# A change to a kernel

A Trainium2 kernel in Tile. Each change is traced through the code before it is run; then its result is given, and at the end why.

## The inputs

From the reference program:

~~~python
kernel_name = 'mk_seq_preln_d2_jaxref_r8_1abd85'
~~~

The reference program's inputs, by name, type and shape:

~~~text
L0_attn_z: float32 [2, 1024, 128]
L0_attn_wq: float32 [128, 64]
L0_attn_wk: float32 [128, 64]
L0_attn_wv: float32 [128, 64]
L0_attn_fcq_w: float32 [64, 1024]
L0_attn_fcq_b: float32 [1024]
L0_attn_fck_w: float32 [64, 1024]
L0_attn_fck_b: float32 [1024]
L0_attn_fcv_w: float32 [64, 1024]
L0_attn_fcv_b: float32 [1024]
L0_attn_fco_w: float32 [1024, 128]
L0_attn_fco_b: float32 [128]
L0_ffn_router_w: float32 [8, 128]
L0_ffn_up_proj: float32 [8, 128, 256]
L0_ffn_down_proj: float32 [8, 128, 128]
L1_attn_W_kv_down: float32 [128, 128]
L1_attn_W_k_up: float32 [128, 128]
L1_attn_W_v_up: float32 [128, 128]
L1_attn_W_q: float32 [128, 128]
L1_attn_W_q_rope: float32 [128, 32]
L1_attn_W_k_rope: float32 [128, 32]
L1_attn_W_o: float32 [128, 128]
L1_ffn_Wr1: float32 [128, 32]
L1_ffn_br1: float32 [32]
L1_ffn_Wr2: float32 [32, 8]
L1_ffn_br2: float32 [8]
L1_ffn_Ws1: float32 [128, 512]
L1_ffn_bs1: float32 [512]
L1_ffn_Ws2: float32 [512, 128]
L1_ffn_bs2: float32 [128]
L1_ffn_We1: float32 [8, 128, 512]
L1_ffn_be1: float32 [8, 512]
L1_ffn_We2: float32 [8, 512, 128]
L1_ffn_be2: float32 [8, 128]
~~~

## The kernel

This version passes the check below. Parts that the changes do not touch are left out, as marked.

~~~python
import math
from contextlib import ExitStack
from itertools import chain
import concourse.bass as bass
import concourse.tile as tile
from concourse import mybir
from concourse.bass_types import dram_disjoint_views
from concourse._compat import with_exitstack
from concourse.masks import make_identity
F32 = mybir.dt.float32
I32 = mybir.dt.int32
U32 = mybir.dt.uint32
AF = mybir.ActivationFunctionType
ALU = mybir.AluOpType
AX = mybir.AxisListType
ET = mybir.EngineType
P = 128
C = 128
NB = 2
T = 1024
NT = T // P
QB = 512
NQB = T // QB
TPB = QB // P
EPS = 1e-5
NEG = -1e30
H0, D0 = 16, 64
H1, D1, DR = 16, 8, 32
NE = 8
NI = 4
def sorted_tiles(nt):
    return (2 * nt * 128 - NE) // 128 + NE
NS = sorted_tiles(NT)
AHEAD = 7
UP_AHEAD = 3
def bc(ap, shape):
    return ap.to_broadcast(list(shape))
@with_exitstack
def two_layers(ctx, tc, a, out):
    nc = tc.nc
    const = ctx.enter_context(tc.tile_pool(name="const", bufs=1))
    psum = {}
    def enter_psum(stack, ns, nt, na):
        for k, bufs in (("s", ns), ("t", nt), ("a", na)):
            psum[k] = stack.enter_context(tc.tile_pool(name=f"ps{k}", bufs=bufs, space=bass.MemoryType.PSUM))
    small = ctx.enter_context(tc.tile_pool(name="small", bufs=4))
    def wide():
        return psum["s"].tile([P, 2 * QB], F32, tag="s", name="ps_s")
    def bank():
        return psum["t"].tile([P, QB], F32, tag="t", name="ps_t")
    def acc_bank():
        return psum["a"].tile([P, QB], F32, tag="a", name="ps_a")
    def load(pool, name, shape, src, eng):
        t = pool.tile(list(shape), F32, tag=name, name=name)
        eng.dma_start(out=t if len(src.shape) == 2 else t.rearrange("p (a b) -> p a b", b=src.shape[-1])
                      if len(shape) == 2 else t, in_=src)
        return t
    xs = []
    for b in range(NB):
        xb = const.tile([P, NT, C], F32, tag=f"x{b}", name=f"x{b}")
# ... lines 61 to 64 left out
    ident = const.tile([P, P], F32, tag="ident", name="ident")
    make_identity(nc, ident)
    ones_row = const.tile([1, P], F32, tag="ones_row", name="ones_row")
    nc.vector.memset(ones_row, 1.0)
    eps_col = const.tile([P, 1], F32, tag="eps_col", name="eps_col")
    nc.vector.memset(eps_col, EPS)
    neg_half = const.tile([P, 1], F32, tag="neg_half", name="neg_half")
    nc.vector.memset(neg_half, -0.5)
    late0 = ctx.enter_context(ExitStack())
    f0w = late0.enter_context(tc.tile_pool(name="f0w", bufs=1, side="right"))
    enter_psum(ctx, 2, 3, 1)
    def root(r, v, gap=1):
        n = r.shape[1]
        w, z = [small.tile([P, NT], F32, tag=f"rt{k}", name=f"rt{k}", bufs=1)[:, :n] for k in range(2)]
        nc.vector.tensor_scalar(w, v, EPS, None, ALU.add)
        nc.gpsimd.tensor_tensor(r, w, bc(neg_half, [P, n]), ALU.pow)
        for _ in range(gap):
            yield
        nc.vector.tensor_tensor(z, r, r, ALU.mult)
        nc.vector.tensor_tensor(z, z, w, ALU.mult)
        nc.vector.tensor_scalar(z, z, -0.5, 1.5, ALU.mult, ALU.add)
        nc.vector.tensor_tensor(r, r, z, ALU.mult)
    def shift(mv, rstd):
        nm = small.tile([P, NT], F32, tag="shift", name="shift", bufs=2)[:, :rstd.shape[1]]
        nc.vector.scalar_tensor_tensor(nm, mv[:, :, 0], -1.0, rstd, ALU.mult, ALU.mult)
        return nm
    def layernorm_steps(b, pool, got, bufs=2, tag="lnT", first=False, gap=1):
        xb = xs[b]
        stats = small.tile([P, NT, 6], F32, tag="bnst", name="bnst", bufs=2)
        mv = small.tile([P, NT, 2], F32, tag="bnmv", name="bnmv", bufs=2)
# ... lines 95 to 99 left out
        rstd = small.tile([P, NT], F32, tag="rstd", name="rstd", bufs=2)
        if first:
            nc.scalar.activation(rstd, mv[:, :, 1], AF.Sqrt, bias=eps_col)
            nc.vector.reciprocal(rstd, rstd)
        else:
            yield from root(rstd, mv[:, :, 1], gap)
            nm = shift(mv, rstd)
            yield
        lnT = pool.tile([C, T], F32, tag=tag, name=tag, bufs=bufs)
        got.append(lnT)
        ys = []
        for n in range(NT // 2 + 1):
# ... lines 112 to 116 left out
            if n < NT // 2:
                for t in (2 * n, 2 * n + 1):
                    y = small.tile([P, C], F32, tag="lny", name="lny", bufs=4)
                    if first:
                        nc.vector.tensor_scalar(y, xb[:, t, :], mv[:, t, 0:1], rstd[:, t:t + 1],
                                                ALU.subtract, ALU.mult)
                    else:
                        nc.scalar.activation(y, xb[:, t, :], AF.Identity, bias=nm[:, t:t + 1], scale=rstd[:, t:t + 1])
                    ys.append(y)
                yield
    def picks(lg, nt, softmax_of_top, hots, gates):
        shape = [P, nt, NE]
        rank = rank3[:, :nt, :]
        def t3(tag):
            return small.tile([P, NT, NE], F32, tag=tag, name=tag, bufs=1)[:, :nt, :]
        def t2(tag):
            return small.tile([P, NT, 1], F32, tag=tag, name=tag, bufs=1)[:, :nt, :]
# ... lines 134 to 142 left out
        def pick(values, tag, hot):
            m, r = t2(f"r_m{tag}"), t2(f"r_k{tag}")
            eq = t3("r_eq")
            nc.vector.tensor_reduce(m[:, :, 0], values, AX.X, ALU.max)
            nc.vector.tensor_tensor(eq, values, bc(m, shape), ALU.is_equal)
            nc.vector.tensor_tensor(eq, eq, rank, ALU.mult)
            nc.vector.tensor_reduce(r[:, :, 0], eq, AX.X, ALU.max)
            nc.vector.tensor_tensor(hot, eq, bc(r, shape), ALU.is_equal)
            return m
        m1 = pick(pr, "1", hots[0])
        yield
        rest = t3("r_rest")
        nc.vector.scalar_tensor_tensor(rest, hots[0], -2.0, pr, ALU.mult, ALU.add)
        m2 = pick(rest, "2", hots[1])
        yield
        den = t2("r_den")
        g1, g2 = gates
        if softmax_of_top:
# ... lines 161 to 164 left out
            nc.vector.tensor_tensor(g2, g2, g1, ALU.mult)
        else:
            nc.vector.tensor_tensor(den, m1, m2, ALU.add)
            nc.vector.reciprocal(den, den)
            nc.vector.tensor_tensor(g1, m1, den, ALU.mult)
            nc.vector.tensor_tensor(g2, m2, den, ALU.mult)
    def gates0(b, got):
# ... lines 172 to 174 left out
        lg = small.tile([P, NT, NE], F32, tag="r_lg", name="r_lg", bufs=1)
        nc.vector.tensor_copy(lg, ps[:, :NT * NE].rearrange("p (t e) -> p t e", e=NE))
        yield
        hot1, hot2 = [small.tile([P, NT, NE], F32, tag=f"r_h{k}", name=f"r_h{k}", bufs=1) for k in (1, 2)]
        g1, g2 = [small.tile([P, NT, 1], F32, tag=f"r_g{k}", name=f"r_g{k}", bufs=1) for k in (1, 2)]
        yield from picks(lg, NT, False, [hot1, hot2], [g1, g2])
        shape = [P, NT, NE]
        gate = small.tile(shape, F32, tag="gate0", name="gate0", bufs=NB)
# ... lines 183 to 186 left out
    def route0(b, pool, tag, bufs, got, gap):
        yield from layernorm_steps(b, pool, got, bufs, tag, gap=gap)
        yield
        yield from gates0(b, got)
# ... lines 191 to 219 left out
    def places(hots, got):
# ... lines 221 to 223 left out
        hot = small.tile([P, NT, NE], F32, tag="s_hot", name="s_hot", bufs=1)[:, :nt, :]
        nc.vector.tensor_tensor(hot, hots[:, 0], hots[:, 1], ALU.add)
        below = f1.tile([P, QB], F32, tag="r1", name="below")[:, :P]
# ... lines 227 to 233 left out
        both = small.tile([P, 2, NT, NE], F32, tag="s_pos", name="s_pos", bufs=1)[:, :, :nt, :]
# ... lines 235 to 242 left out
        wide_e = small.tile(square, F32, tag="s_sq", name="s_sq", bufs=1)
        tiles = small.tile([P, NE], F32, tag="s_tl", name="s_tl", bufs=1)
        upto = small.tile([P, 1, NE], F32, tag="s_up", name="s_up", bufs=1)
# ... lines 246 to 249 left out
        base = small.tile([P, 1, NE], F32, tag="s_bs", name="s_bs", bufs=1)
# ... lines 251 to 253 left out
        rows = small.tile([P, 2 * NT], F32, tag="s_rw", name="s_rw", bufs=1)[:, :2 * nt].rearrange("p (k t) -> p k t", k=2)
# ... lines 255 to 257 left out
        ge = small.tile([1, NS, NE], F32, tag="s_ge", name="s_ge", bufs=1)[:, :ns, :]
        ef = small.tile([1, NS], F32, tag="s_ef", name="s_ef", bufs=1)[:, :ns]
        ei = small.tile([1, NS], I32, tag="s_ei", name="s_ei", bufs=2)[:, :ns]
# ... lines 261 to 264 left out
    def tokens_of(rows, gates, got):
# ... lines 266 to 269 left out
        ge = f1.tile([P, QB], F32, tag="r1", name="ge")[:, :n * (ns + 1)].rearrange("p (n s) -> p n s", n=n)
        nc.vector.tensor_tensor(ge, bc(rows.unsqueeze(2), [P, n, ns + 1]),
                                bc(steps128[:, :, :ns + 1], [P, n, ns + 1]), ALU.is_ge)
        low = small.tile([P, 2 * NT], F32, tag="s_lo", name="s_lo", bufs=1)[:, :n]
# ... lines 274 to 276 left out
        tile_hot = a1.tile([P, 2 * QB], F32, tag="hs", name="hot")[:, :2 * n * ns].rearrange("p (n o s) -> p n o s", n=n, o=2)
# ... lines 278 to 284 left out
        place_hot = f1.tile([P, 2 * NT, P], F32, tag="place_hot", name="place_hot")
# ... lines 286 to 290 left out
        at = bank()
# ... lines 292 to 294 left out
        atT = f1.tile([P, QB], F32, tag="r1", name="atT")[:2 * ns, :P]
        nc.scalar.copy(atT, at[:2 * ns, :P])
        yield
        at = bank()
        nc.tensor.transpose(at[:, :2 * ns], atT, ident[:2 * ns, :2 * ns])
        gate = small.tile([P, NS], F32, tag="s_gt", name="s_gt", bufs=NB)[:, :ns]
        nc.scalar.copy(gate, at[:, ns:2 * ns])
        row = at[:, :ns]
        idx = small.tile([P, NS], F32, tag="s_ix", name="s_ix", bufs=2)[:, :ns]
        nc.vector.scalar_tensor_tensor(idx, row, 0.0, nobody[:, :ns], ALU.is_equal, ALU.mult)
        to = small.tile([P, NS], U32, tag="s_to", name="s_to", bufs=NB)[:, :ns]
        nc.vector.scalar_tensor_tensor(to, row, -1.0, idx, ALU.add, ALU.add)
        idx = small.tile([P, NS], F32, tag="s_ix", name="s_ix", bufs=2)[:, :ns]
        nc.vector.tensor_scalar(idx, row, float(T), -float(T), ALU.is_gt, ALU.mult)
        nc.vector.scalar_tensor_tensor(idx, row, -1.0, idx, ALU.add, ALU.add)
        token = small.tile([P, NS], U32, tag="s_id", name="s_id", bufs=NB)[:, :ns]
        nc.vector.tensor_scalar(token, idx, 0.0, None, ALU.max)
        got += [token, to, gate]
    zero = const.tile([P, 1], F32, tag="zero", name="zero")
    nc.gpsimd.memset(zero, 0.0)
    routed0 = {0: [], 1: []}
    with ExitStack() as st:
        w0 = st.enter_context(tc.tile_pool(name="w0", bufs=1))
        a0 = st.enter_context(tc.tile_pool(name="a0", bufs=1))
        dr = st.enter_context(tc.tile_pool(name="dr0", bufs=2, space=bass.MemoryType.DRAM))
        NP = H0 // 2
        wqk = load(w0, "wqk", [C, 2 * D0], a["wqk"], nc.scalar)
        wv = load(w0, "wv", [C, D0], a["wv"], nc.scalar)
        fcqk = w0.tile([P, H0 * D0], F32, tag="fcqk", name="fcqk")
# ... lines 324 to 330 left out
        scaled_bq = w0.tile([P, NP], F32, tag="scaled_bq", name="scaled_bq")
# ... lines 332 to 334 left out
        steps128 = const.tile([P, 1, NS + 1], F32, tag="steps128", name="steps128")
        before = const.tile([P, NE, NE], F32, tag="before", name="before")
        nth = const.tile([1, NS], F32, tag="nth", name="nth")
# ... lines 338 to 345 left out
        def latents(b):
# ... lines 347 to 349 left out
            zqk = a0.tile([P, T], F32, tag="zqk", name="zqk", bufs=2)
            zv = a0.tile([P, NT, D0], F32, tag="zv", name="zv", bufs=2)
# ... lines 352 to 363 left out
        def output_weights():
            fcvT = w0.tile([P, NP, D0], F32, tag="fcvT", name="fcvT")
# ... lines 366 to 379 left out
        def output_bias():
            ps = bank()
            for j in range(NP):
                nc.tensor.matmul(ps[:1, :C], bias["v"][:, j:j + 1], fco[:, j, :],
                                 start=(j == 0), stop=(j == NP - 1))
            row = w0.tile([1, C], F32, tag="obrow", name="obrow")
            nc.vector.tensor_tensor(row, ps[:1, :C], fco_b, ALU.add)
            ps = bank()
            nc.tensor.matmul(ps[:, :C], ones_row, row, start=True, stop=True)
            full = w0.tile([P, C], F32, tag="obias", name="obias")
            nc.vector.tensor_copy(full, ps[:, :C])
            return full
        pairs = {}
        def project_qk(b, pr, n):
            if n == 0:
                qk = a0.tile([P, 2, T], F32, tag="qk", name="qk", bufs=2)
                pairs[b, pr] = qk
            qk = pairs[b, pr]
            z, cols = lat[b][0], slice(n * QB, (n + 1) * QB)
            got = [acc_bank(), bank()]
            for h in range(2):
                rows = slice(h * D0, (h + 1) * D0)
                nc.tensor.matmul(got[h], fcqk[rows, pr * P:(pr + 1) * P], z[rows, cols], start=True, stop=True)
            for h, (scale, add) in enumerate(((1.0 / math.sqrt(D0), scaled_bq), (1.0, bias["k"]))):
                nc.scalar.activation(qk[:, h, cols], got[h], AF.Identity, bias=add[:, pr:pr + 1], scale=scale)
        units = [(b, pr, qt) for b in range(NB) for pr in range(NP) for qt in range(NT)]
        N = len(units)
        probs, probsT, sums, recips, accs, aoTs = {}, {}, {}, {}, {}, {}
        def scores(i):
            b, pr, qt = units[i]
            qk = pairs[b, pr]
            s = [wide(), wide()]
            for n in range(2):
                for h in range(2):
                    rows = slice(h * D0, (h + 1) * D0)
                    nc.tensor.matmul(s[h][:, n * QB:(n + 1) * QB], qk[rows, 0, qt * P:(qt + 1) * P],
                                     qk[rows, 1, n * QB:(n + 1) * QB], start=True, stop=True)
            return s
        def maximum(s):
            nmx = small.tile([P, 1], F32, tag="nmx", name="nmx", bufs=4)
            p = a0.tile([P, T], F32, tag="p", name="p", bufs=4)
            nc.vector.tensor_tensor_reduce(p, s, bc(zero, [P, T]), -1.0, 3e38, ALU.add, ALU.min, nmx)
            return p, nmx
        def exponentials(i, moved):
            b, pr, qt = units[i]
            if qt == 0:
                sums[b, pr] = small.tile([P, 2, NT], F32, tag="ssum0", name="ssum0", bufs=3)
            ssum = sums[b, pr]
            probs[i] = []
            for h, (p, nmx) in enumerate(moved):
                nc.scalar.activation(p, p, AF.Exp, bias=nmx, scale=-1.0, accum_out=ssum[:, h, qt:qt + 1])
                probs[i].append(p)
        def reciprocals(key):
            rs = small.tile([P, 2, NT], F32, tag="rs0", name="rs0", bufs=2)
            nc.vector.reciprocal(rs, sums.pop(key))
            return rs
        def scale(key, rs):
# ... lines 437 to 439 left out
            rows = small.tile([2 * NT, P], F32, tag="rsT0", name="rsT0", bufs=2)
            nc.scalar.copy(rows, ps[:2 * NT, :P])
            r = a0.tile([P, T], F32, tag="recip", name="recip", bufs=2)
            flat = dr.tile([2, T], F32, tag="flat", name="flat")
# ... lines 444 to 448 left out
        def fill(i, h):
            ps = [bank(), bank()]
            for k in range(NT):
                for r in range(2):
                    rows = slice(r * 64, (r + 1) * 64)
                    nc.tensor.transpose(ps[r][:, k * 64:(k + 1) * 64], probs[i][h][rows, k * P:(k + 1) * P],
                                        ident[rows, rows])
            return ps
        def evict(i, h, ps, copy):
            for r in range(2):
                copy(probsT[i][h][:, :, r * 64:(r + 1) * 64], ps[r].rearrange("p (j q) -> p j q", q=64))
        def values(i):
# ... lines 461 to 471 left out
            if qt % TPB == TPB - 1:
                if (pr, qt) == (0, TPB - 1):
                    aoTs[b] = a0.tile([P, NP, T], F32, tag="aoT", name="aoT", bufs=2)
                nb = qt // TPB
                nc.vector.tensor_copy(aoTs[b][:, pr, nb * QB:(nb + 1) * QB], acc)
        def project_out(b, t0, nt, js):
            ps = bank()
            for q in range(nt):
                t = t0 + q
                for j in js:
                    nc.tensor.matmul(ps[:, q * C:(q + 1) * C], aoTs[b][:, j, t * P:(t + 1) * P], wout[:, j, :],
                                     start=(j == js[0]), stop=(j == js[-1]))
            xv = xs[b][:, t0:t0 + nt, :].rearrange("p t c -> p (t c)")
            nc.vector.tensor_tensor(xv, ps[:, :nt * C], xv, ALU.add)
        with tc.manual_schedule(engines={ET.PE, ET.DVE, ET.Activation}):
# ... lines 487 to 491 left out
            wout = w0.tile([P, NP, C], F32, tag="wout", name="wout")
            extra = [latents(1), output_weights()]
            routing = route0(0, f0w, "lnT", 1, routed0[0], 1)
            temp = [lambda: a0.tile([P, T], F32, tag="pT", name="h0", bufs=6)[:, :QB],
                    lambda: a0.tile([P, T], F32, tag="p", name="o0", bufs=4)[:, :QB]]
            experts = experts0(0, routed0[0], temp)
            for i in range(N + 3):
                s = scores(i) if i < N else None
                if 1 <= i <= N:
                    probsT[i - 1] = [a0.tile([P, NT, P], F32, tag="pT", name="pT", bufs=6) for _ in range(2)]
                    evict(i - 1, 0, fill(i - 1, 0), nc.scalar.copy)
                if i < N:
                    exponentials(i, [maximum(s[0]), maximum(s[1])])
                done = units[i - 2][:2] if i >= NT and i % NT == 1 else None
                if done:
                    rs = reciprocals(done)
# ... lines 508 to 512 left out
                if i >= N:
                    if i == N + 1:
                        scale(done, rs)
                        for t0 in (0, TPB):
                            project_out(NB - 1, t0, TPB, range(NP - 1))
                    experts(i < N + 2)
                    continue
                b, pr, qt = units[i]
                after = (b, pr + 1) if pr + 1 < NP else (b + 1, 0)
                if after[0] < NB and qt in (1, 5):
                    project_qk(*after, qt // TPB)
# ... lines 524 to 538 left out
    w1 = ctx.enter_context(tc.tile_pool(name="w1", bufs=1))
    wkv = load(w1, "wkv", [C, C], a["w_kv_down"], nc.sync)
    wqk1 = {}
    for k in "qk":
        w = w1.tile([C, 3, 2, 64], F32, tag=f"w{k}1", name=f"w{k}1")
# ... lines 544 to 551 left out
    wo1 = w1.tile([H1 * D1, 2, C], F32, tag="wo1", name="wo1")
# ... lines 553 to 555 left out
    cosT = w1.tile([P, T], F32, tag="cosT", name="cosT")
    sinT = w1.tile([P, T], F32, tag="sinT", name="sinT")
    hmask = w1.tile([P, 4], F32, tag="hmask", name="hmask")
# ... lines 559 to 566 left out
    cmask = w1.tile([P, T], F32, tag="cmask", name="cmask")
    nc.gpsimd.memset(cmask[:, :T - P], 0.0)
    nc.sync.dma_start(out=cmask[:, T - P:], in_=a["c_causal"])
    a1 = ctx.enter_context(tc.tile_pool(name="a1", bufs=1))
    vx = a1.tile([P, NT, 4, 104], F32, tag="vx", name="vx")
    nc.gpsimd.memset(vx, 0.0)
    qTs, kTs, ckvs, qms = {}, {}, {}, {}
    def prepare(b):
        got = []
        yield from layernorm_steps(b, a1, got, 1, gap=1 if b else 5)
        lnT = got[0]
        def latents():
            ckvs[b] = a1.tile([C, T], F32, tag="ckv", name="ckv")
            for n in range(NQB):
                yield
                cols = slice(n * QB, (n + 1) * QB)
                ps = bank()
                nc.tensor.matmul(ps, wkv, lnT[:, cols], start=True, stop=True)
                nc.scalar.copy(ckvs[b][:, cols], ps)
        def rotated(k, src, scale, keep, bufs):
            w = wqk1[k].rearrange("c m o d -> c m (o d)")
            keep[b] = o = [a1.tile([P, T], F32, tag=f"{k}{g}", name=f"{k}{g}", bufs=bufs) for g in range(2)]
            for n in range(NQB):
                cols = slice(n * QB, (n + 1) * QB)
                rot = a1.tile([P, QB], F32, tag="rot", name="rot", bufs=2)
# ... lines 592 to 598 left out
        def queries():
            yield from rotated("q", lnT, 1.0 / math.sqrt(D1 + DR), qTs, 1)
# ... lines 601 to 606 left out
    def mask_queries(b, qt):
        qm = a1.tile([P, 8, P], F32, tag="qm", name="qm", bufs=2)
        for g in range(2):
            nc.gpsimd.tensor_tensor(qm[:, g * 4:(g + 1) * 4, :],
                                    bc(qTs[b][g][:, qt * P:(qt + 1) * P].unsqueeze(1), [P, 4, P]),
                                    bc(hmask.unsqueeze(2), [P, 4, P]), ALU.mult)
        qms[b, qt] = qm
    def spread_values(b):
        for n in range(NQB):
            ps = bank()
            for q in range(TPB):
                t = n * TPB + q
                nc.tensor.matmul(ps[:, q * P:(q + 1) * P], ckvs[b][:, t * P:(t + 1) * P], wv1,
                                 start=True, stop=True)
            for h in range(4):
                nc.vector.tensor_copy(vx[:, n * TPB:(n + 1) * TPB, :, h * 32:h * 32 + D1],
                                      ps.rearrange("p (t g h d) -> p t g h d", t=TPB, g=4, d=D1)[:, :, :, h, :])
    with tc.manual_schedule(engines={ET.PE, ET.DVE, ET.Activation, ET.Pool}):
        temp[:] = [lambda: a1.tile([P, 2 * T], F32, tag="pT", name="h0", bufs=2)[:, :QB],
                   lambda: a1.tile([P, 2 * T], F32, tag="p", name="o0", bufs=2)[:, :QB]]
        routing = route0(1, a1, "k0", 2, routed0[1], 5)
        while experts():
            for _ in range(2):
                next(routing, None)
        for _ in routing:
            pass
        steps = prepare(0)
        left = 0
        experts = experts0(1, routed0[1], temp)
        experts()
        while experts():
            for _ in range(2):
                left += next(steps, 1) is None
        for _ in steps:
# ... lines 641 to 644 left out
    w2 = ctx.enter_context(tc.tile_pool(name="w2", bufs=1, side="right"))
# ... lines 646 to 650 left out
    bs1h = w2.tile([P, NI], F32, tag="bs1h", name="bs1h")
# ... lines 652 to 657 left out
    f1 = ctx.enter_context(tc.tile_pool(name="f1", bufs=1, side="right"))
    dr1 = ctx.enter_context(tc.tile_pool(name="dr1", bufs=1, space=bass.MemoryType.DRAM))
    normed, results, views = [], [], []
    for b in range(NB):
        normed.append(dr1.tile([T, C], F32, tag="normed", name="normed", bufs=NB))
        results.append(nc.dram_tensor(f"results{b}", (2 * T + NS * P, C), F32).ap())
        views.append(dram_disjoint_views(results[b], NS))
    upper = load(w2, "upper", [P, P], a["c_causal"], nc.gpsimd)
    ones = w2.tile([P, P], F32, tag="ones", name="ones")
    nc.gpsimd.memset(ones, 1.0)
    number = w2.tile([P, 2, NT], F32, tag="number", name="number")
    nc.gpsimd.iota(number, [[T, 2], [P, NT]], base=1, channel_multiplier=1, allow_small_or_imprecise_dtypes=True)
    place = w2.tile([P, P], F32, tag="place", name="place")
    nc.gpsimd.iota(place, [[1, P]], base=0, channel_multiplier=0, allow_small_or_imprecise_dtypes=True)
    nobody = w2.tile([P, NS], F32, tag="nobody", name="nobody")
    nc.gpsimd.iota(nobody, [[P, NS]], base=2 * T + 1, channel_multiplier=1, allow_small_or_imprecise_dtypes=True)
    ys, norms, hots, gains, rows_of, tiles_of = {}, {}, {}, {}, {}, {}
    def route1(b, t0, nt, tag_y, tag_n):
        if t0 == 0:
            y = a1.tile([P, T], F32, tag=tag_y, name="y1", bufs=1 if tag_y == "ckv" else 2)
            ys[b] = y.rearrange("p (t c) -> p t c", c=C)
            norms[b] = a1.tile([C, T], F32, tag=tag_n, name="lnT1", bufs=1 if tag_n == "lnT" else 2)
            gains[b] = small.tile([P, 2, NT], F32, tag="s_g", name="s_g", bufs=NB)
            hots[b] = small.tile([P, 2, NT, NE], F32, tag="s_h", name="s_h", bufs=NB)
        y, lnT = ys[b], norms[b]
        tiles = slice(t0, t0 + nt)
        cols = slice(t0 * P, (t0 + nt) * P)
        n = nt * P
        mv = small.tile([P, NT, 2], F32, tag="bnmv", name="bnmv", bufs=2)
        stats = small.tile([P, NT, 6], F32, tag="bnst", name="bnst", bufs=2)
        for t in range(t0, t0 + nt):
            nc.vector.bn_stats(stats[:, t, :], xs[b][:, t, :])
            nc.vector.bn_aggr(mv[:, t, :], stats[:, t, :])
        yield
        rstd = small.tile([P, NT], F32, tag="rstd", name="rstd", bufs=2)[:, tiles]
        yield from root(rstd, mv[:, tiles, 1], 2 if nt == 1 else 1)
        nm = shift(mv[:, tiles], rstd)
        for q in range(nt):
            nc.scalar.activation(y[:, t0 + q, :], xs[b][:, t0 + q, :], AF.Identity, bias=nm[:, q:q + 1],
                                 scale=rstd[:, q:q + 1])
        yield
        ps = bank()
        for q in range(nt):
            t = t0 + q
            nc.tensor.transpose(ps[:, q * P:(q + 1) * P], y[:, t, :], ident)
        nc.scalar.copy(lnT[:, cols], ps[:, :n])
        if nt > 1:
            nc.sync.dma_start(out=normed[b][t0 * P:(t0 + nt) * P, :].rearrange("(t p) c -> p t c", p=P),
                              in_=y[:, tiles, :])
        nc.gpsimd.tensor_tensor(xs[b][:, tiles, :], xs[b][:, tiles, :], bc(bs2.unsqueeze(1), [P, nt, C]), ALU.add)
        yield
        r1 = f1.tile([P, QB], F32, tag="r1", name="r1")
        nc.vector.memset(r1[32:33, :n], 1.0)
        ps = bank()
        nc.tensor.matmul(ps[:32, :n], wr1, lnT[:, cols], start=True, stop=True)
        nc.vector.tensor_scalar(r1[:32, :n], ps[:32, :n], br1, 0.0, ALU.add, ALU.max)
        yield
        ps = bank()
        for q in range(nt):
            nc.tensor.matmul(ps[:, q * NE:(q + 1) * NE], r1[:33, q * P:(q + 1) * P], wr2, start=True, stop=True)
        logits = small.tile([P, NT, NE], F32, tag="r_lg", name="r_lg", bufs=1)[:, :nt, :]
        nc.vector.tensor_copy(logits, ps[:, :nt * NE].rearrange("p (t e) -> p t e", e=NE))
        yield from picks(logits, nt, True, [hots[b][:, k, tiles, :] for k in range(2)],
                         [gains[b][:, k, tiles].unsqueeze(2) for k in range(2)])
        yield
    def send1(b, nt):
        got = []
        yield from places(hots[b][:, :, :nt], got)
        rows, tiles_of[b] = got
        yield
        got = []
        yield from tokens_of(rows, gains[b][:, :, :nt], got)
        rows_of[b] = got
        yield
    def biased1(ps, bias):
        h = f1.tile([P, NI * P], F32, tag="h1", name="h1", bufs=3)
        nc.vector.tensor_tensor(h.rearrange("p (f t) -> p f t", f=NI), ps.rearrange("p (f t) -> p f t", f=NI),
                                bc(bias.unsqueeze(2), [P, NI, P]), ALU.add)
        th = f1.tile([P, NI * P], F32, tag="th1", name="th1", bufs=1)
        nc.scalar.activation(th, h, AF.Tanh, scale=0.5)
        return h, th
    def hidden1(h, th):
        nc.vector.scalar_tensor_tensor(h, th, 1.0, h, ALU.add, ALU.mult)
        return h
    def expert_weights(e):
        w = f1.tile([C, NI * P], F32, tag="we1", name="we1", bufs=UP_AHEAD + 1)
        nc.sync.dma_start(out=w, in_=a["we1"][bass.ds(e, 1)].rearrange("e c d -> (e c) d"))
        return w
    def experts1(b, nt, early):
# ... lines 747 to 749 left out
        def fetch(s):
            if s < ns:
                got[s] = f1.tile([P, C], F32, tag="back", name="back", bufs=AHEAD + 1)
                nc.gpsimd.indirect_dma_start(
                    out=got[s], out_offset=None, in_=normed[b][:nt * P, :],
                    in_offset=bass.IndirectOffsetOnAxis(ap=token[:, s:s + 1], axis=0))
        def numbers(s0):
            n = min(TPB, ns - s0)
            _, v = nc.values_load_multi_w_load_instructions(
                tiles_of[b][:, s0:s0 + n], engines={ET.SP, ET.PE, ET.DVE}, min_val=0, max_val=NE - 1,
                skip_runtime_bounds_check_because="a count that is limited to NE - 1")
            for s in range(s0, s0 + n):
                vals[s] = v[s - s0]
        def first(s):
            if s < ns:
                if s % TPB == 0:
                    numbers(s)
                up[s] = expert_weights(vals[s])
        for s in range(AHEAD):
            fetch(s)
            if (s + 1) % early == 0:
# ... lines 771 to 773 left out
        for i in range(-1, ns + 3):
            yield
            fetch(i + AHEAD + 1)
            if i >= 3:
                j = i - 3
# ... lines 779 to 792 left out
            if 2 <= i <= ns + 1:
                j = i - 2
                for f in range(NI):
                    nc.tensor.matmul(ps[:, :C], h[j][:, f * P:(f + 1) * P],
                                     we2[:, bass.ds((vals[j] * NI + f) * C, C)],
                                     start=(f == 0), stop=(f == NI - 1))
            for q in range(0 if i < 0 else i + 2, min(i + 3, ns)):
                nc.tensor.transpose(ps[:, (2 + q % 2) * C:(3 + q % 2) * C], got.pop(q), ident)
            if 2 <= i <= ns + 1:
                o[j] = f1.tile([P, C], F32, tag="o1", name="o1", bufs=6)
                nc.vector.scalar_tensor_tensor(o[j], ps[:, :C], 0.5, be2[:, bass.ds(vals[j] * C, C)],
                                               ALU.mult, ALU.add)
            for q in range(0 if i < 0 else i + 2, min(i + 3, ns)):
                xT[q] = f1.tile([C, P], F32, tag="xT1", name="xT1", bufs=3)
                nc.scalar.copy(xT[q], ps[:, (2 + q % 2) * C:(3 + q % 2) * C])
    def all_experts1(b, t):
        gate = small.tile([P, 2, NE], F32, tag="gate1", name="gate1", bufs=1)
# ... lines 810 to 814 left out
        for i in range(NE + 3):
# ... lines 816 to 828 left out
            if 2 <= i <= NE + 1:
# ... lines 830 to 834 left out
                o[e] = f1.tile([P, C], F32, tag="o1", name="o1", bufs=6)
                nc.vector.scalar_tensor_tensor(o[e], ps[:, :C], 0.5, be2[:, e * C:(e + 1) * C], ALU.mult, ALU.add)
            yield
    def store(b, t0, nt):
        rows = slice(t0 * P, (t0 + nt) * P)
        nc.sync.dma_start(out=out[b, rows, :].rearrange("(t p) c -> p t c", p=P), in_=xs[b][:, t0:t0 + nt, :])
    def combine1(b, nt, wait):
        for _ in range(wait):
            yield
        z = a1.tile([P, 2, NT, C], F32, tag="pT", name="z", bufs=2)
        groups = [(t0, min(TPB, nt - t0)) for t0 in range(0, nt, TPB)]
        for t0, n in groups:
            for k in range(2):
                rows = k * T + t0 * P
                nc.sync.dma_start(out=z[:, k, t0:t0 + n], in_=results[b][rows:rows + n * P, :].rearrange("(t p) c -> p t c", p=P))
        for _ in range(4):
            yield
        for t0, n in groups:
            yield
            xv = xs[b][:, t0:t0 + n, :]
            for k in range(2):
                nc.vector.tensor_tensor(xv, z[:, k, t0:t0 + n], xv, ALU.add)
            store(b, t0, n)
    def shared1(b, n):
        cols = slice(n * QB, (n + 1) * QB)
        xv = xs[b][:, n * TPB:(n + 1) * TPB, :].rearrange("p t c -> p (t c)")
        begun = None
        def end():
            h, th = begun
            nc.vector.scalar_tensor_tensor(h, th, 1.0, h, ALU.add, ALU.mult)
        for i2 in range(NI // 2):
            hs = a1.tile([P, 2 * QB], F32, tag="hs", name="hs").rearrange("p (i n) -> p i n", i=2)
            for i in (0, 1):
                if i:
                    end()
                f = 2 * i2 + i
                x, h = bank(), hs[:, i, :]
                nc.tensor.matmul(x, ws1[:, f * P:(f + 1) * P], norms[b][:, cols], start=True, stop=True)
                nc.scalar.activation(h, x, AF.Identity, bias=bs1[:, f:f + 1])
                th = a1.tile([P, QB], F32, tag="rot", name="ths", bufs=2)
                nc.scalar.activation(th, x, AF.Tanh, bias=bs1h[:, f:f + 1], scale=0.5)
                begun = h, th
                yield
            end()
            yield
            ps = bank()
            for q in range(TPB):
                for i in (0, 1):
                    nc.tensor.matmul(ps[:, q * C:(q + 1) * C], hs[:, i, q * P:(q + 1) * P], ws2[:, 2 * i2 + i, :],
                                     start=(i == 0), stop=(i == 1))
            nc.vector.scalar_tensor_tensor(xv, ps, 0.5, xv, ALU.mult, ALU.add)
            yield
    with ExitStack():
        units = [(b, qt, pr) for b in range(NB) for qt in range(NT) for pr in range(8)]
        N = len(units)
        probs, probsT, sums, recips, accs, outs = {}, {}, {}, {}, {}, {}
        def short(i):
            return i < N and units[i][1] < TPB
        def scores(i):
            b, qt, pr = units[i]
            nk = (qt + 1) * P
            if short(i):
                both = wide()
                s = [both[:, h * QB:(h + 1) * QB] for h in range(2)]
            else:
                s = [wide(), wide()]
            for n in range((nk + QB - 1) // QB):
                w = min(QB, nk - n * QB)
                for h in range(2):
                    rows = slice(h * 64, h * 64 + 64)
                    nc.tensor.matmul(s[h][:, n * QB:n * QB + w], qms[b, qt][rows, pr, :],
                                     kTs[b][pr // 4][rows, n * QB:n * QB + w], start=True, stop=True)
            return s
        def maximum(i, s, to):
            nk = (units[i][1] + 1) * P
            nmx = small.tile([P, 1], F32, tag="nmx", name="nmx", bufs=4)
            nc.vector.tensor_tensor_reduce(to[:, :nk], s[:, :nk], cmask[:, T - nk:], -1.0, 3e38,
                                           ALU.add, ALU.min, nmx)
            return nmx
        def maxima(i, s):
            if short(i):
                return s, [maximum(i, s[h], s[h]) for h in range(2)]
            p = a1.tile([P, 2, T], F32, tag="p", name="p", bufs=2)
            return [p[:, h, :] for h in range(2)], [maximum(i, s[h], p[:, h, :]) for h in range(2)], p
        def exponentials(i, s, nmx, p=None):
            b, qt, pr = units[i]
            nk = (qt + 1) * P
            if pr == 0:
                sums[b, qt] = small.tile([P, H1], F32, tag="ssum1", name="ssum1", bufs=2)
            if p is None:
                p = a1.tile([P, 2, T], F32, tag="p", name="p", bufs=2)
            probs[i] = p
            for h in range(2):
                head = pr // 4 * 8 + h * 4 + pr % 4
                nc.scalar.activation(p[:, h, :nk], s[h][:, :nk], AF.Exp, bias=nmx[h], scale=-1.0,
                                     accum_out=sums[b, qt][:, head:head + 1])
        def blocks(i):
            return [(h, j) for h in range(2) for j in range(units[i][1] + 1)]
        def fill(i, f):
            ps = [bank(), bank()]
            for c, (h, j) in enumerate(blocks(i)[8 * f:8 * f + 8]):
                for r in range(2):
                    rows = slice(r * 64, (r + 1) * 64)
                    nc.tensor.transpose(ps[r][:, c * 64:(c + 1) * 64], probs[i][rows, h, j * P:(j + 1) * P],
                                        ident[rows, rows])
            return ps
        def evict(i, f, r, ps, copy):
            n = min(8, len(blocks(i)) - 8 * f)
            copy(probsT[i][:, 8 * f:8 * f + n, r * 64:(r + 1) * 64],
                 ps[r][:, :n * 64].rearrange("p (j q) -> p j q", q=64))
        def reciprocals(key):
            full = small.tile([P, H1 + H1 // 2, D1], F32, tag="rsw1", name="rsw1", bufs=1)
            total = sums.pop(key)
            nc.vector.reciprocal(full[:, :H1, :], bc(total.unsqueeze(2), [P, H1, D1]))
            nc.vector.reciprocal(full[:, H1:, :], bc(total[:, :H1 // 2].unsqueeze(2), [P, H1 // 2, D1]))
            return full.rearrange("p h d -> p (h d)")
        def spread(key, full):
            ps = bank()
            for k in range(2):
                nc.tensor.matmul(ps[:, k * P:(k + 1) * P], full[:, k * 64:k * 64 + P], ident, start=True, stop=True)
            r = small.tile([P, 2 * P], F32, tag="recip1", name="recip1", bufs=1)
            nc.scalar.copy(r, ps[:, :2 * P])
            recips[key] = r
        def values(i):
            b, qt, pr = units[i]
            if pr == 0:
                accs[b, qt] = acc_bank()
            acc = accs[b, qt]
            for j in range(qt + 1):
                for h in range(2):
                    g = pr // 4 * 2 + h
                    k = j % 2
                    to = (g + 2 * k) % 4
                    nc.tensor.matmul(acc[to * 32:(to + 1) * 32, k * P:(k + 1) * P],
                                     vx[:, j, g, pr % 4 * 24:pr % 4 * 24 + 32], probsT[i][:, h * (qt + 1) + j, :],
                                     start=(pr % 4 == 0 and j < 2), stop=(pr % 4 == 3 and j + 2 > qt))
            del probsT[i]
            if pr == 7:
                n = min(2, qt + 1) * P
                aoT = small.tile([H1 * D1, 2 * P], F32, tag="ao1", name="ao1", bufs=1)
                nc.vector.tensor_tensor(aoT[:, :n], acc[:, :n], recips.pop((b, qt))[:, :n], ALU.mult)
                outs[b, qt] = aoT
        def project_out(b, qt):
            ps = bank()
            aoT = outs.pop((b, qt))
            for k in range(min(2, qt + 1)):
                nc.tensor.matmul(ps[:, :C], aoT[:, k * P:(k + 1) * P], wo1[:, k, :], start=(k == 0),
                                 stop=(k == min(1, qt)))
            xv = xs[b][:, qt, :]
            nc.vector.tensor_tensor(xv, ps[:, :C], xv, ALU.add)
        with tc.manual_schedule(engines={ET.PE, ET.DVE, ET.Activation, ET.Pool}):
            steps = prepare(1)
            experts = experts1(0, NT, AHEAD)
            last = N // 2 + 8 * (NT - 1) + 3
            side = [(N // 2 + 3, route1(0, 0, TPB, "ckv", "lnT")), (0, route1(0, TPB, TPB, "ckv", "lnT")),
                    (0, send1(0, NT)), (0, shared1(0, 0)), (0, shared1(0, 1)),
                    (N // 2 + 8 * TPB + 3, route1(1, 0, TPB, "k0", "k1")),
                    (last, route1(1, TPB, 3, "k0", "k1")), (0, send1(1, NT - 1))]
            def work(i):
                while side and i >= side[0][0] and next(side[0][1], N) is not None:
                    side.pop(0)
            issued, ended = {}, None
            def issue(i):
                s = scores(i)
                issued[i] = maxima(i, s)
            for i in range(N + 3):
                ends = units[i - 1][:2] if 1 <= i <= N and units[i - 1][2] == 7 else None
                ahead = short(i) and short(i + 1)
                if i < N and i not in issued:
                    if ahead:
                        issue(i)
                    else:
                        s = scores(i)
                if ahead:
                    issue(i + 1)
                if ended:
                    spread(*ended)
                ended = None
                if 1 <= i <= N:
                    probsT[i - 1] = a1.tile([P, 2 * NT, P], F32, tag="pT", name="pT", bufs=2)
                    ps = fill(i - 1, 0)
                    if not short(i - 1):
                        for r in range(2):
                            evict(i - 1, 0, r, ps, nc.scalar.copy)
                if i < N:
                    if i in issued:
                        exponentials(i, *issued.pop(i))
                    else:
                        exponentials(i, *maxima(i, s))
                if 1 <= i <= N and short(i - 1):
                    evict(i - 1, 0, 0, ps, nc.vector.tensor_copy)
                    evict(i - 1, 0, 1, ps, nc.scalar.copy)
                if ends:
                    ended = ends, reciprocals(ends)
                if i >= last:
                    work(i)
                if 2 <= i <= N + 1:
                    values(i - 2)
                    if units[i - 2] == (0, NT - 1, 7):
                        spread_values(1)
                if 1 <= i <= N and not short(i - 1):
                    ps = fill(i - 1, 1)
                    for r in range(2):
                        evict(i - 1, 1, r, ps, nc.vector.tensor_copy)
                probs.pop(i - 1, None)
                if i >= 3 and units[i - 3][2] == 7:
                    project_out(*units[i - 3][:2])
                work(i)
                if i >= N // 2 + 8 * TPB and i % 2:
                    next(experts, None)
                if i < N:
                    b, qt, pr = units[i]
                    if b == 0 and qt >= 2 and (i % 2 or qt >= NT - 2) and (left > 6 or (qt, pr) >= (NT - 2, 3)):
                        next(steps, None)
                        left -= 1
                    if (b, qt, pr) == (0, NT - 1, 4):
                        for _ in steps:
                            pass
                    if qt + 1 < NT and pr == 0:
                        mask_queries(b, qt + 1)
                    elif b + 1 < NB and (qt, pr) == (NT - 1, 5):
                        mask_queries(b + 1, 0)
            def run(*steps):
                return any([next(g, N) is None for g in steps])
            half, rest = shared1(1, 0), chain(route1(1, NT - 1, 1, "k0", "k1"), shared1(1, 1))
            while side:
                work(N)
                run(experts) or run(half)
                run(rest)
            after = experts1(1, NT - 1, 1)
            for _ in range(AHEAD):
                run(after)
                run(experts) or run(half) or run(rest)
            while run(experts):
                run(after)
            combining = combine1(0, NT, 6)
            while run(after):
                run(half) or run(rest)
                run(combining)
            while run(half) or run(rest):
                pass
            dense, combining = all_experts1(1, NT - 1), combine1(1, NT - 1, 0)
            while run(combining, dense):
                pass
            store(1, NT - 1, 1)
def _arrays(i):
    import numpy as np
    def row(v):
        return np.asarray(v).reshape(1, -1)
    def rotary(w):
        w = np.asarray(w)
        return [w, w[:, DR // 2:], w[:, :DR // 2]]
    def heads_and_rotary(w, r):
        w = np.asarray(w)
        return np.stack([np.concatenate([w[:, g * 64:(g + 1) * 64], *rotary(r)], 1) for g in range(2)])
    a0 = {k: np.asarray(i[f"L0_attn_{k}"]) for k in
          ("z", "wq", "wk", "wv", "fcq_w", "fcq_b", "fck_w", "fck_b", "fcv_w", "fcv_b", "fco_w", "fco_b")}
    f1 = {k: np.asarray(i[f"L1_ffn_{k}"]) for k in
          ("Wr1", "br1", "Wr2", "br2", "Ws1", "bs1", "Ws2", "bs2", "We1", "be1", "We2", "be2")}
    a = {
        "x": a0["z"], "wqk": np.concatenate([a0["wq"], a0["wk"]], 1), "wv": a0["wv"],
        "fco_w": a0["fco_w"], "fco_b": row(a0["fco_b"]),
        "router_w": np.asarray(i["L0_ffn_router_w"]).T,
        "up_proj": i["L0_ffn_up_proj"], "down_proj": i["L0_ffn_down_proj"],
        "w_kv_down": i["L1_attn_W_kv_down"], "w_v_up": i["L1_attn_W_v_up"], "w_o": i["L1_attn_W_o"],
        "wk1": heads_and_rotary(i["L1_attn_W_k_up"], i["L1_attn_W_k_rope"]),
        "wq1": heads_and_rotary(i["L1_attn_W_q"], i["L1_attn_W_q_rope"]),
        "wr1": f1["Wr1"], "br1": f1["br1"].reshape(-1, 1),
        "wr2": np.concatenate([f1["Wr2"], row(f1["br2"])], 0),
        "ws1": f1["Ws1"], "bs1": f1["bs1"].reshape(NI, P).T, "ws2": f1["Ws2"], "bs2": f1["bs2"].reshape(-1, 1),
        "we1": f1["We1"], "be1": f1["be1"].reshape(NE, NI, P).transpose(2, 0, 1),
        "we2": f1["We2"], "be2": f1["be2"],
    }
    for k in "qkv":
        a[f"fc{k}"] = np.concatenate([a0[f"fc{k}_w"], row(a0[f"fc{k}_b"])], 0)
    f = np.float32
    inv_freq = (f(1.0) / f(10000.0) ** (np.arange(0, DR, 2, dtype=f) / f(DR))).astype(f)
    angle = np.outer(np.arange(T, dtype=f), inv_freq).astype(f).T
    cos, sin = np.cos(angle), np.sin(angle)
    a["c_rope"] = np.concatenate([cos, cos, -sin, sin], 0).astype(f)
    hmask = np.zeros((64 + DR, 8), f)
    for h in range(8):
        hmask[h * D1:(h + 1) * D1, h] = 1.0
    hmask[64:] = 1.0
    a["c_hmask"] = hmask
    a["c_causal"] = np.triu(np.full((P, P), NEG, f), 1)
    a["c_rank"] = np.broadcast_to(np.arange(NE, 0, -1).astype(f), (P, NT, NE))
    return {k: np.ascontiguousarray(v) for k, v in a.items()}
def kernel(**inputs):
    import concourse.bacc as bacc
    from concourse.bass_utils import run_bass_kernel_spmd
    nc = bacc.Bacc("TRN2", target_bir_lowering=False, num_devices=1)
    arrays = _arrays(inputs)
    aps = {k: nc.dram_tensor(f"in_{k}", v.shape, mybir.dt.from_np(v.dtype), kind="ExternalInput").ap()
           for k, v in arrays.items()}
    out = nc.dram_tensor("out_x", (NB, T, C), F32, kind="ExternalOutput").ap()
    with tile.TileContext(nc) as tc:
        two_layers(tc, aps, out)
    r = run_bass_kernel_spmd(nc, [{f"in_{k}": v for k, v in arrays.items()}], core_ids=[0])
    return r.results[0]["out_x"]
~~~

## The check

Each version is built for the chip and then run in the instruction-level simulator with its race detector on. The run must end, and the outputs must be finite and agree with the reference within bounds. A version can fail by a data race, a semaphore race, a deadlock, NaN or inf, wrong values, a read of memory that it has not written, or a refusal by the build. The simulator fills memory that was never written with NaN and refuses most reads of bytes that still belong to an earlier tile. Tile gives a tile its slot at its first write; tiles of one tag take their slots in the order in which the code first writes them, while other ready work may be reordered; a deadlock over slots is found when the kernel is built.

## Change 1, to the kernel above

~~~diff
--- before.py
+++ after.py
@@ -1057,10 +1057,14 @@
             def run(*steps):
                 return any([next(g, N) is None for g in steps])
             half, rest = shared1(1, 0), chain(route1(1, NT - 1, 1, "k0", "k1"), shared1(1, 1))
+            k = 0
             while side:
                 work(N)
-                run(experts) or run(half)
+                run(half) or run(experts)
+                if k % 2:
+                    run(experts)
                 run(rest)
+                k += 1
             after = experts1(1, NT - 1, 1)
             for _ in range(AHEAD):
                 run(after)
~~~

### Trace

1. The diff has one hunk, in the tail loop `while side:`. It adds a Python counter `k`. It turns `run(experts) or run(half)` into `run(half) or run(experts)`, with one more `run(experts)` on odd `k`. No tile, shape or index changes, only the emission order. `half` touches tag "hs" (a1, default one buffer), tag "rot" (two), ps_t banks and `xs[1][:, 0:4]`. `experts` touches "back" (8), "we1", "xT1", "o1" and PSUM.

2. What is left in `side` at the loop? N = 2·8·8 = 128 and `last` = 64+56+3 = 123. From i = 123 to 130 `work` runs twice a trip, at most 16 calls. `route1(1, TPB, 3, ...)` prints eight yields: stats, root, y, lnT, r1, two in `picks`, and the last. `send1(1, 7)` therefore gets about eight calls before the loop, fewer if left-out lines of `picks` yield. The yields inside `places` and `tokens_of` are partly left out, so the exact remainder cannot be counted.

3. Did `half` overlap `side` before? `experts1(0, NT, AHEAD)` has ns = (2048-8)//128+8 = 23, so the printed `for i in range(-1, ns + 3)` alone yields 27 times. It is advanced on odd i from 97 to 129, 17 times. At least ten calls remain, so until they were spent `run(experts)` was true and `half` did not start. Now `half` starts on trip 0, alongside the rest of `send1`.

4. Are the operands of `half` ready? `norms[1][:, 0:512]` comes from `route1(1, 0, TPB, ...)`, which must leave `side` before the second route. The write of `xs[1][:, 0:4]` is disjoint from tile 7 in `rest`. Tile orders the accesses, which closes a race there.

5. Does slower `experts` starve "back"? With one setup yield, call 17 ends body i = 13, so tiles 16 to 21 are held and only `fetch(22)` is outstanding. That makes seven of eight slots. `after` adds one fetch per trip while `run(experts)` transposes one tile per trip, so each wait falls on a transpose emitted at about that point. No cycle shows.

6. Do two users meet on tag "hs"? `shared1` writes `hs` by `nc.scalar.activation(h, x, AF.Identity, ...)` and keeps it through three more calls: call 2 runs `end()` on DVE and fills i = 1, call 3 runs `end()`, call 4 reads `hs[:, i, ...]` on PE. Calls 5 to 8 repeat this with a second tile. `tokens_of`, inside `send1`, has `a1.tile([P, 2 * QB], F32, tag="hs", name="hot")`: the same pool, tag and single slot.

7. Trip 0: `work(N)`, then call 1 of `half` takes "hs". Trip 1: `work(N)` may emit the first write of `tile_hot`. That write must wait for the release of `hs`, which depends on `end()` on DVE and the matmuls on PE, emitted later. The block is under `tc.manual_schedule(engines={ET.PE, ET.DVE, ET.Activation, ET.Pool})`, so a blocked write on DVE stays ahead of `end()`, which frees the slot. That is a cycle. The same holds before calls 3, 4, 6, 7 and 8. Only a first write before call 1, between calls 4 and 5, or after call 8 escapes it.

8. What if `tile_hot` was written in the main loop and is still to be read? Then the ACT write in call 1 waits for those readers. Later `end()` on DVE waits for ACT, and PE work in `tokens_of` shares banks with `x`, which ACT must drain. This clears only if the readers come before anything that needs ACT. The lines that read it are left out.

9. Do the other tags close? "rot" has two buffers and only `half` uses it here until `shared1(1, 1)`. "r1" is shared by `rest` and `send1` exactly in the old order. PSUM tiles of `half` are drained within the call that fills them.

10. The weighing: no race, unwritten read or illegal operand appears. The fault that stands is the single "hs" slot, now contended between `half` and `tokens_of`, which formerly ran apart. It can strike if `tile_hot` is first written, or still live, once the tail loop has begun. `tile_hot` comes late in `send1`, after all of `places`, and about eight calls are spent earlier, so this is likelier than not. The forecast is a slot deadlock found by the build; a pass would need `tile_hot` to be finished before trip 0.

Verdict before the run: it deadlocks (chance of passing: 36 in 100).

### Result

The version deadlocked.

~~~text
DeadlockException: Deadlock detected!
Tile hs_18421 (needed by I-18424, InstActivation from kernel.py::873) is waiting for a slot of tag 'hs' (without tag= or offset=, a tile's tag is its name) of pool 'a1' (bufs=1); all of that tag's slots are held by hot_18408.
Tile ps_t_18458 (needed by I-18459, InstMatmult from kernel.py::796) is waiting for a slot of tag 't' of pool 'pst' (bufs=3); all of that tag's slots are held by ps_t_18422, ps_t_18433, ps_t_18447.
Tile we1_18516 (needed by I-18517, InstDMACopy from kernel.py::744) is waiting for a slot of tag 'we1' (without tag= or offset=, a tile's tag is its name) of pool 'f1' (bufs=4); all of that tag's slots are held by we1_18033, we1_18245, we1_18396, we1_18456.
If the tiles on a line above must be live at the same time, raise bufs= for their tag or give some of them another tag.
  line 1135, in kernel: with tile.TileContext(nc) as tc:
~~~

## Trying a fix

Step 8 found this. hs_18421, written by the activation at kernel.py::873, waits for hot_18408 on the single "hs" slot, which stalls ACT. Its input, likely ps_t_18422, then keeps its bank; PE stops at ps_t_18458, likely before the readers of hot_18408. Tag "ckv" supplies a separate idle slot.

~~~diff
--- before.py
+++ after.py
@@ -275,5 +275,5 @@
         nc.vector.scalar_tensor_tensor(low, low, -float(P), rows, ALU.mult, ALU.add)
         yield
-        tile_hot = a1.tile([P, 2 * QB], F32, tag="hs", name="hot")[:, :2 * n * ns].rearrange("p (n o s) -> p n o s", n=n, o=2)
+        tile_hot = a1.tile([P, 2 * QB], F32, tag="ckv", name="hot")[:, :2 * n * ns].rearrange("p (n o s) -> p n o s", n=n, o=2)
         nc.vector.tensor_tensor(tile_hot[:, :, 0, :], ge[:, :, :ns], ge[:, :, 1:], ALU.subtract)
         shape = [P, nt, ns]
~~~

"ckv" has one slot of T = 2 * QB floats, so space stays equal. Its last printed user, ys[0], is read before send1(0, NT) starts, and batch 1 uses "k0". The half generator ends before shared1(1, 1) takes "hs". Remaining risks are left-out users of "ckv" or "rot" and the overlap of experts with after on "we1" and "back"; recounted, "back" stays within eight. A pass is likely. Chance of passing: 82 in 100.

The patched version passed the check.

The run confirms that another tag for `tile_hot` removes the deadlock and that no second fault showed in the check; the patched version was not run on a chip. The patch cures the fault and keeps the whole change, `half` beside `send1` included. It gives up only the separation of `tile_hot` from the earlier "ckv" tiles. The try guessed at left-out lines for the readers of `hot_18408`.

## Why change 1 failed

The rule: one slot cannot serve two live tiles, and a wait for it never ends when the instructions that would free the slot stand behind work that needs the waiter. It comes from the single "hs" slot of `a1` and the fixed order of `tc.manual_schedule`. Before the change, `run(experts) or run(half)` kept `half` out of the whole `while side:` loop.

On a chip. The build stops while the instructions are being ordered, so no program exists and nothing reaches a chip.

The trace in hindsight. Step 6 decided it, by finding `tokens_of` and `shared1` on one slot of tag "hs". Step 8 then gave the kind of order that occurred: a live `tile_hot` blocks a ScalarE write of `half`.

In step 7, "call 1 of `half` takes "hs"" is not settled by the message: the waiting tile may be that of call 1 or of call 5. Either way `tile_hot` held the slot, so a `tile_hot` that waits for `end()` is not the deadlock reported. A first write of it before call 1 or "between calls 4 and 5" escapes only the cycle of step 7: the next call of `half` that asks for "hs" must then wait for the readers of `tile_hot`. Its "The same holds before calls 3, 4, 6, 7 and 8" overreaches for calls 4 and 8: by then every `end()` of that tile is emitted, and only matmuls on TensorE are left to free the slot.

Step 9's "drained within the call that fills them" holds for emission order only, and does not show that a bank comes free when ScalarE is blocked.

The result settles the doubt of step 10: `tile_hot` was still live once the tail loop had begun. Steps 2, 7 and 8 rested on left-out lines.

To carry over. When an edit starts one generator while another is unfinished under a manual schedule, list every tag that both use and whose slots may all be held, different `name=` included. The plain safe case is that the last use of the tile that holds the slot is emitted before the first write of the tile that needs it. Where that use is emitted later, check that neither it nor anything it stands behind or waits for, on any engine, needs the waiting tile or stands behind its first write, directly or through another slot.
